# A change to a kernel

A Trainium2 kernel in raw Bass. Each change is traced through the code before it is run; then its result is given, and at the end why.

## The inputs

From the reference program:

~~~python
kernel_name = 'mk_adaln_attn_ffn_d2_seqx_r4_0cb072'
~~~

The reference program's inputs, by name, type and shape:

~~~text
x: float32 [8, 512, 256]
condB_tauraws: float32 [8]
cond_256: float32 [8, 64]
condB_bn2: float32 [8]
cond_1024: float32 [8, 256]
itok_B_0_7: int32 [8]
itok_B_0_6: int32 [8]
L0_cond_tau_ctx: float32 []
L0_cond_Wg: float32 [256, 512]
L0_cond_bg: float32 [256]
L0_cond_Wn1: float32 [64, 256]
L0_cond_bn1: float32 [64]
L0_cond_Wsoma: float32 [256, 256]
L0_cond_bsoma: float32 [256]
L0_cond_Wtemp: float32 [256, 256]
L0_cond_btemp: float32 [256]
L0_cond_Wout: float32 [256, 256]
L0_cond_gamma: float32 [256]
L0_cond_beta: float32 [256]
L0_attn_W_in: float32 [1024, 256]
L0_attn_conv_w: float32 [512, 1, 4]
L0_attn_conv_b: float32 [512]
L0_attn_W_x: float32 [96, 512]
L0_attn_W_dt: float32 [512, 64]
L0_attn_b_dt: float32 [512]
L0_attn_A_raw: float32 [16, 512]
L0_attn_D: float32 [512]
L0_attn_W_out: float32 [256, 512]
L0_cond2_weight: float32 [8, 256, 256]
L0_cond2_bias: float32 [8, 256]
L0_ffn_Wg: float32 [256, 8]
L0_ffn_bg: float32 [8]
L0_ffn_W1: float32 [8, 256, 512]
L0_ffn_b1: float32 [8, 512]
L0_ffn_W2: float32 [8, 512, 256]
L0_ffn_b2: float32 [8, 256]
L1_cond_wi: float32 [1024, 256]
L1_cond_wo: float32 [256, 1024]
L1_cond_common_wi_a: float32 [16, 256]
L1_cond_common_wi_b: float32 [1024, 16]
L1_cond_common_wo_a: float32 [16, 1024]
L1_cond_common_wo_b: float32 [256, 16]
L1_cond_experts_wi_a: float32 [8, 16, 256]
L1_cond_experts_wi_b: float32 [8, 1024, 16]
L1_cond_experts_wo_a: float32 [8, 16, 1024]
L1_cond_experts_wo_b: float32 [8, 256, 16]
L1_attn_Wq: float32 [512, 256]
L1_attn_Wk: float32 [512, 256]
L1_attn_Wv: float32 [2048, 256]
L1_cond2_down_w: float32 [8, 256, 128]
L1_cond2_down_b: float32 [8, 128]
L1_cond2_up_w: float32 [8, 128, 256]
L1_cond2_up_b: float32 [8, 256]
L1_cond2_ln_g: float32 [8, 256]
L1_cond2_ln_b: float32 [8, 256]
L1_ffn_Wg: float32 [256, 32]
L1_ffn_W1: float32 [32, 256, 128]
L1_ffn_W2: float32 [32, 128, 256]
L1_ffn_W3: float32 [32, 256, 128]
L1_ffn_Ws1: float32 [256, 256]
L1_ffn_Ws2: float32 [256, 256]
L1_ffn_Ws3: float32 [256, 256]
~~~

## The kernel

This version passes the check below. Parts that the changes do not touch are left out, as marked.

~~~python
from contextlib import ExitStack
import numpy as np
import concourse.bass as bass
from concourse import mybir
F32 = mybir.dt.float32
BF16 = mybir.dt.bfloat16
I32 = mybir.dt.int32
ALU = mybir.AluOpType
ACT = mybir.ActivationFunctionType
X = mybir.AxisListType.X
P = 128
B = 8
T = 512
TT = T // P
# ... lines 15 to 20 left out
NS = 16
# ... lines 22 to 26 left out
R = 16
NH, RH = 8, 64
E1, K1, H1 = 32, 4, 128
ES = 2
N = B * T
CAP = 4 * (B * T * K1) // E1
EPS = 1e-5
GATE_EPS = 1e-9
TEMP = 5.0
class Mixture:
    def __init__(self, experts, chosen, most):
        self.E, self.K = experts, chosen
        self.cap = most
        self.region = most
        tiles = N * chosen // P + experts
        self.tiles = (tiles + 3) // 4 * 4
        self.spare = experts * most
        self.none = self.spare + self.tiles * P
        self.places = self.none + P
        self.dropped = self.tiles * P
M0 = Mixture(E0, K0, N)
M1 = Mixture(E1, K1, CAP)
class Chain:
    def __init__(self, eng, sem):
        self.eng, self.sem, self.n = eng, sem, 0
    def step(self, ins):
        ins.then_inc(self.sem, 1)
        self.n += 1
    def all_but(self, k):
        if self.n > k:
            self.eng.wait_ge(self.sem, self.n - k)
    def link(self, ins):
        self.step(ins)
        self.eng.wait_ge(self.sem, self.n)
def build(nc, a, out):
    with ExitStack() as ctx:
        uses = {}
        def sb(name, shape, dt=F32, scope=ctx):
            uses[name] = uses.get(name, 0) + 1
            return scope.enter_context(nc.sbuf_tensor(f"{name}_{uses[name]}", shape, dt))
        sems = []
        def sem(name):
            s = ctx.enter_context(nc.semaphore(name))
            sems.append(s)
            return s
        ps = ctx.enter_context(nc.psum_tensor("ps", [P, 8, 512], F32))
        ident = sb("ident", [P, P])
        ones = sb("ones", [P, P])
        mean = sb("mean", [P, P])
        tri = sb("tri", [P, P])
        epst = sb("epst", [P, 1])
        zero_ids = sb("zero_ids", [P, M1.places // P], I32)
        zero_row = sb("zero_row", [1, D])
        off = sb("off", [P, E0 + E1])
        steps = sb("steps", [P, N // P])
# ... lines 82 to 87 stand in the diff
        y = sb("y", [P, DC, T])
        ids = sb("ids", [1, 2], I32)
        tab_e = sb("tab_e", [1, M1.tiles], I32)
        tab_r = sb("tab_r", [1, M1.tiles], I32)
        def dram(name, shape, dt=F32):
            return nc.dram_tensor(name, shape, dt).ap()
        for M, n in ((M0, "0"), (M1, "1")):
            M.rows = dram("rows" + n, [N, D])
            M.list = dram("list" + n, [M.places, 1], I32)
            M.outs = dram("outs" + n, [M.dropped + 1, D])
            M.place = dram("place" + n, [B, P, TT * M.K])
            M.weight = dram("weight" + n, [B, P, TT * M.K])
        x1d = dram("x1d", [B, P, DC, T])
        resd = dram("resd", [B, P, TT, D])
        masks = sem("masks_made")
        scratch = sem("scratch_cleared")
        with nc.Block() as block:
            @block.gpsimd
            def _(pool):
                for t, v in ((epst, EPS), (ones, 1.0), (mean, 1.0 / D), (ident, 0.0), (tri, 1.0), (carry, 0.0),
# ... lines 108 to 114 stand in the diff
                                   base=0, pattern=[[1, P]], channel_multiplier=-1).then_inc(masks, 1)
                small = dict(allow_small_or_imprecise_dtypes=True)
                pool.iota(off[:, 0:E0], pattern=[[M0.region, E0]], base=-1, channel_multiplier=0, **small).then_inc(masks, 1)
                pool.iota(off[:, E0:], pattern=[[M1.region, E1]], base=-1, channel_multiplier=0, **small).then_inc(masks, 1)
                pool.iota(steps[:, :], pattern=[[P, N // P]], base=0, channel_multiplier=0, **small).then_inc(masks, 1)
                pool.iota(tile_no[:, :], pattern=[[1, M1.tiles]], base=0, channel_multiplier=0, **small).then_inc(masks, 1)
                pool.iota(eno[:, :], pattern=[[1, E1]], base=0, channel_multiplier=0, **small).then_inc(masks, 1)
                pool.iota(tok[:, :], pattern=[[P, TT]], base=0, channel_multiplier=1, **small).then_inc(masks, 1)
            @block.sync
            def _(sp):
                sp.wait_ge(masks, 8)
                for M in (M0, M1):
                    sp.dma_start(M.list.rearrange("(p f) o -> p (f o)", p=P),
                                 zero_ids[:, 0:M.places // P]).then_inc(scratch, 16)
                    sp.dma_start(M.outs[M.dropped:M.dropped + 1, :], zero_row[:, :]).then_inc(scratch, 16)
                sp.wait_ge(scratch, 64)
        def load_first(st):
            def sb(name, shape, dt=F32):
                return st.enter_context(nc.sbuf_tensor("w_" + name, shape, dt))
            Wg = sb("Wg", [P, 4, D])
# ... lines 135 to 162 left out
            clear = sem("padding_cleared")
            su = sem("setup_step")
            exps = sem("setup_exps")
            with nc.Block() as block:
                @block.gpsimd
                def _(pool):
                    for t in (Wn2, Wdt, h1, dts, sel):
                        pool.memset(t[:], 0.0).then_inc(clear, 1)
                    for g in range(3):
                        pool.wait_ge(clear, 5 + g)
                        pool.affine_select(out=sel[:, :, :], in_=sel[:, :, :], compare_op=ALU.not_equal, fill=1.0,
                                           base=-32 * g, pattern=[[-1, 2 * NS], [0, P]],
                                           channel_multiplier=1).then_inc(clear, 1)
                @block.sync
                def _(sp):
                    for t, name in loads:
                        sp.dma_start(t if isinstance(t, bass.AP) else t[:], a[name]).then_inc(ld, 16)
                    sp.dma_start(tau[:, 0:NTR], a["tau"].partition_broadcast(P)).then_inc(ld, 16)
                    sp.dma_start(tau[:, NTR:NTR + 1], a["tau_ctx"].partition_broadcast(P)).then_inc(ld, 16)
                    sp.dma_start(bn2[:, :], a["bn2"].partition_broadcast(P)).then_inc(ld, 16)
                    sp.dma_start(bg0[:, :], a["bg0"].partition_broadcast(P)).then_inc(ld, 16)
                    sp.wait_ge(clear, 2)
                    sp.dma_start(Wn2[0:HN, :], a["Wn2"]).then_inc(ld, 16)
                    sp.dma_start(Wdt[0:DTR, :], a["Wdt"]).then_inc(ld, 16)
                    sp.wait_ge(ld, 16 * (len(loads) + 6))
                @block.scalar
                def _(act):
                    act.wait_ge(ld, 16 * (len(loads) + 6))
                    act.wait_ge(exps, 1)
                    act.activation(alpha[:, :], tau[:, :], ACT.Exp).then_inc(exps, 1)
                    act.activation(An[:, :, :], An[:, :, :], ACT.Exp).then_inc(exps, 1)
                    act.wait_ge(exps, 4)
                    act.activation(blend[:, :, :], blend[:, :, :], ACT.Exp).then_inc(exps, 1)
# ... lines 196 to 221 left out
        def load_second(st):
            def sb(name, shape, dt=F32):
                return st.enter_context(nc.sbuf_tensor("w_" + name, shape, dt))
# ... lines 225 to 230 left out
            Wg1 = sb("Wg1", [P, DC, E1])
            Wq = sb("Wq", [P, DC, NH * RH])
            Wk = sb("Wk", [P, DC, NH * RH])
            Wv = sb("Wv", [P, DC, NH * D])
            Wsh = sb("Wsh", [P, ES, 2 * DC * H1 + D])
            low = sb("low", [P, 2, T])
            ld = sem("second_weights_loaded")
            clear = sem("second_padding_cleared")
            with nc.Block() as block:
                @block.gpsimd
# ... lines 241 to 246 stand in the diff
                def _(sp):
                    for t, name in ((wi, "wi"), (wo, "wo"), (Ai[:, :, 0:R], "Aic"), (Ao[:, :, 0:R], "Aoc"), (Wg1, "Wg1"),
                                    (Wq, "Wq"), (Wk, "Wk"), (Wv, "Wv"), (Wsh, "Wsh")):
                        sp.dma_start(t if isinstance(t, bass.AP) else t[:], a[name]).then_inc(ld, 16)
                    sp.wait_ge(clear, 2)
                    sp.dma_start(Bi[0:R, :], a["Bic"]).then_inc(ld, 16)
                    sp.dma_start(Bo[0:R, :], a["Boc"]).then_inc(ld, 16)
                    sp.wait_ge(ld, 16 * 11)
            return wi, wo, Ai, Bi, Ao, Bo, Wg1, Wq, Wk, Wv, Wsh, low
        for M, n in ((M0, "first"), (M1, "second")):
            M.listed = sem(f"tokens_listed_{n}")
# ... lines 258 to 286 left out
        r_pl = sem("route_places_ready")
# ... lines 288 to 307 left out
        def product(pe, dst, pairs, done=None):
            for i, (lhsT, rhs) in enumerate(pairs):
                last = pe.matmul(dst, lhsT, rhs, start=(i == 0), stop=(i == len(pairs) - 1))
            if done is not None:
                last.then_inc(done, 1)
        def choose(dve, ch, gate_exp, logits, probs, tmp, srt, small, E, K):
            def wide(t):
                return t.unsqueeze(2).to_broadcast([P, TT, E])
            ch.link(dve.tensor_reduce(small[:, 0, :], logits, X, ALU.max))
            dve.tensor_tensor(probs, logits, wide(small[:, 0, :]), ALU.subtract).then_inc(gate_exp, 1)
            dve.wait_ge(gate_exp, 2)
            ch.link(dve.tensor_reduce(small[:, 1, :], probs, X, ALU.add))
            ch.link(dve.reciprocal(small[:, 1, :], small[:, 1, :]))
            ch.link(dve.tensor_tensor(probs, probs, wide(small[:, 1, :]), ALU.mult))
            for t in range(TT):
                ch.step(dve.max(srt[:, t, :], probs[:, t, :]))
            ch.all_but(0)
            kth = srt[:, :, K - 1:K].to_broadcast([P, TT, E])
            ch.link(dve.tensor_tensor(tmp[:, 0], probs, kth, ALU.is_gt))
            ch.link(dve.tensor_tensor(tmp[:, 1], probs, kth, ALU.is_equal))
            ch.link(dve.tensor_reduce(small[:, 2, :], tmp[:, 0], X, ALU.add))
            for t in range(TT):
# ... lines 330 to 335 stand in the diff
                soma = sb("soma", [P, DC, T], scope=st)
                wg = sb("wg", [P, DC, T], scope=st)
                gated = sb("gated", [P, DC, T], scope=st)
                mod = sb("mod", [P, NTR, T], scope=st)
                gm = sb("gm", [P, DC, T], scope=st)
                tr = sb("tr", [P, DC, T], scope=st)
                tempo = sb("tempo", [P, DC, T], scope=st)
                tg = sb("tg", [P, DC, T], scope=st)
                sg = sb("sg", [P, DC, T], scope=st)
                sq = sb("sq", [P, DC, T], scope=st)
                std = sb("std", [P, T], scope=st)
# ... lines 347 to 352 stand in the diff
                    @block.tensor
                    def _(pe):
                        pe.wait_ge(c_in, 16)
                        product(pe, ps[0:HN, 0, :], [(Wn1[:, k, :], x[:, k, :]) for k in range(DC)], c_h1)
                        for j in range(DC):
                            product(pe, ps[:, 1 + j, :], [(Wsoma[:, k, j * P:(j + 1) * P], x[:, k, :])
                                                          for k in range(DC)], c_soma)
                        pe.wait_ge(c_ctx, DC)
                        for j in range(DC):
                            product(pe, ps[:, 3 + j, :],
                                    [(Wg[:, k, j * P:(j + 1) * P], x[:, k, :]) for k in range(DC)]
# ... lines 364 to 565 left out
                        def _(act):
                            for n in range(NS):
                                if n >= 2:
                                    act.wait_ge(s_h, n - 1)
                                for j in range(JI):
                                    act.activation(dA[:, n % 2, j, :], dl[:, j, :], ACT.Exp,
                                                   scale=An[:, j, n:n + 1]).then_inc(s_da, 1)
# ... lines 573 to 619 left out
        def finish_choice(dve, ch, tmp, small, E, K):
            ch.link(dve.tensor_scalar(small[:, 2, :], small[:, 2, :], -1.0, float(K), ALU.mult, ALU.add))
            ch.link(dve.tensor_tensor(tmp[:, 2], tmp[:, 2], small[:, 2, :].unsqueeze(2).to_broadcast([P, TT, E]),
# ... lines 623 to 625 left out
        def subject_layer(b):
            with ExitStack() as st:
# ... lines 628 to 630 left out
                with nc.Block() as block:
                    @block.sync
                    def _(sp):
                        sp.dma_start(ids[0:1, 0:1], a["subject"][b]).then_inc(f_id, 16)
                        sp.wait_ge(f_id, 16)
                        subject = sp.value_load(ids[0:1, 0:1], min_val=0, max_val=7)
                        sp.dma_start(ws[:, :], a["Wsub"][subject]).then_inc(f_w, 16)
                        sp.dma_start(x1d[b], x[:, :, :]).then_inc(f_st, 16)
                        sp.wait_ge(f_st, 16)
                    @block.tensor
                    def _(pe):
                        pe.wait_ge(f_w, 16)
                        for j in range(DC):
                            product(pe, ps[:, j, :], [(wsub[:, k, j * P:(j + 1) * P], x[:, k, :]) for k in range(DC)],
                                    f_y)
                    @block.scalar
                    def _(act):
                        for j in range(DC):
                            act.wait_ge(f_y, j + 1)
                            act.activation(y[:, j, :], ps[:, j, :], ACT.Identity, bias=bsub[:, j:j + 1]).then_inc(f_ya, 1)
        def route(b, M, Wr, scale, bias=None, limit=False, renorm=False, shared=None):
            E, K = M.E, M.K
            base = off[:, 0:E0] if M is M0 else off[:, E0:]
            with ExitStack() as st:
                pb = sb("pb", [P, TT, E], scope=st)
                lg = sb("lg", [P, TT, E], scope=st)
                wgt = sb("wgt", [P, TT, E], scope=st)
                tmp = sb("tmp", [P, 3, TT, E], scope=st)
# ... lines 659 to 667 stand in the diff
                    hh = sb("hh", [P, ES, T], scope=st)
                    res = sb("res", [P, TT, D], scope=st)
                with nc.Block() as block:
                    @block.tensor
                    def _(pe):
                        for t in range(TT):
                            product(pe, ps[:, 6, t * E:(t + 1) * E], [(y[:, k, t * P:(t + 1) * P], Wr[:, k, :])
                                                                      for k in range(DC)], r_lg)
                        for t in range(TT):
                            for j in range(DC):
# ... lines 678 to 720 left out
                    def _(dve):
# ... lines 722 to 728 left out
                        choose(dve, ch, r_ex, logits, pb[:, :, :], tmp, srt, small, E, K)
                        finish_choice(dve, ch, tmp, small, E, K)
# ... lines 731 to 737 left out
                        if renorm:
                            ch.link(dve.tensor_reduce(small[:, 3, :], wgt[:, :, :], X, ALU.add))
                            ch.link(dve.tensor_scalar(small[:, 3, :], small[:, 3, :], GATE_EPS, None, ALU.add))
                            ch.link(dve.reciprocal(small[:, 3, :], small[:, 3, :]))
                            ch.link(dve.tensor_tensor(wgt[:, :, :], wgt[:, :, :],
                                                      small[:, 3, :].unsqueeze(2).to_broadcast([P, TT, E]), ALU.mult))
# ... lines 744 to 747 left out
                        ch.step(dve.tensor_tensor(carry[:, 0:E], carry[:, 0:E], ps[:, 7, TT * E:(TT + 1) * E], ALU.add))
                        if limit:
                            ch.link(dve.tensor_scalar(tmp[:, 2], tmp[:, 1], float(M.cap), None, ALU.is_le))
                            ch.link(dve.tensor_tensor(tmp[:, 0], tmp[:, 0], tmp[:, 2], ALU.mult))
                            ch.link(dve.tensor_tensor(wgt[:, :, :], wgt[:, :, :], tmp[:, 2], ALU.mult))
                        ch.link(dve.tensor_tensor(tmp[:, 1], tmp[:, 1], base.unsqueeze(1).to_broadcast([P, TT, E]),
                                                  ALU.add))
                        ch.link(dve.tensor_scalar(tmp[:, 1], tmp[:, 1], -1.0, float(M.none), ALU.mult, ALU.add))
                        ch.link(dve.tensor_tensor(tmp[:, 1], tmp[:, 1], tmp[:, 0], ALU.mult))
                        for t in range(TT):
# ... lines 758 to 765 stand in the diff
                            ch.link(dve.tensor_tensor(tmp[:, 2], tmp[:, 1], srt[:, :, k:k + 1].to_broadcast([P, TT, E]),
                                                      ALU.is_equal))
                            ch.link(dve.tensor_tensor(tmp[:, 2], tmp[:, 2], wgt[:, :, :], ALU.mult))
                            dve.tensor_reduce(pw[:, :, k], tmp[:, 2], X, ALU.add).then_inc(r_pl, 1)
                            dve.wait_ge(r_pl, k + 3)
                        if shared is not None:
                            dve.wait_ge(h_st, 2)
                            for i in range(2):
                                dve.wait_ge(h_dn, 2 * i + 2)
# ... lines 775 to 788 stand in the diff
                        sp.wait_ge(r_rd, 1)
                        sp.dma_start(M.rows.rearrange("(b t p) d -> b p t d", b=B, p=P)[b], rows[:, :, :]).then_inc(r_out, 16)
                        sp.wait_ge(r_pl, 2 + K)
                        sp.dma_start(M.place[b], pl[:, :, :].rearrange("p t k -> p (t k)")).then_inc(r_out, 16)
                        sp.dma_start(M.weight[b], pw[:, :, :].rearrange("p t k -> p (t k)")).then_inc(r_out, 16)
                        if shared is not None:
                            sp.wait_ge(h_acc, 2)
                            sp.dma_start(resd[b], res[:, :, :]).then_inc(r_out, 16)
                        sp.wait_ge(r_out, 16 * (4 if shared is not None else 3))
        def experts(M, wu, wd, wname, biases=None):
            E, NT = M.E, M.tiles
            width = wu.shape[3]
            JK = wd.shape[2]
            with ExitStack() as st:
# ... lines 803 to 807 left out
                idt = sb("idt", [P, 4], I32, scope=st)
                hold = sb("hold", [1, 1], scope=st)
                xg = sb("xg", [P, 4, D], scope=st)
                xT = sb("xT", [P, 2, D], scope=st)
                pre = sb("pre", [P, 2, width], scope=st)
                hd = sb("hd", [P, 2, JK * P], scope=st)
                hT = sb("hT", [P, 2, JK * P], scope=st)
                og = sb("og", [P, 4, D], scope=st)
                with nc.Block() as block:
                    @block.sync
                    def _(sp):
# ... lines 819 to 824 stand in the diff
                        J = M.region // P
                        ch.link(dve.tensor_tensor(cmpn[:, :, :], carry[:, 0:E].unsqueeze(2).to_broadcast([P, E, J]),
                                                  steps[:, 0:J].unsqueeze(1).to_broadcast([P, E, J]), ALU.is_gt))
                        ch.link(dve.tensor_reduce(nt[:, :], cmpn[:, :, :], X, ALU.add))
                        ch.link(dve.tensor_tensor_scan(ends[:, :], nt[:, :], nt[:, :], 0.0, ALU.add, ALU.max))
                        ch.link(dve.tensor_tensor(le[:, :, :], ends[0:1, :].unsqueeze(1).to_broadcast([1, NT, E]),
                                                  tile_no[0:1, 0:NT].unsqueeze(2).to_broadcast([1, NT, E]), ALU.is_le))
                        ch.link(dve.tensor_reduce(ti[:, 0, :], le[:, :, :], X, ALU.add))
                        ch.link(dve.tensor_tensor(le[:, :, :], le[:, :, :],
                                                  nt[0:1, :].unsqueeze(1).to_broadcast([1, NT, E]), ALU.mult))
                        ch.link(dve.tensor_reduce(ti[:, 1, :], le[:, :, :], X, ALU.add))
                        ch.link(dve.tensor_tensor(ti[:, 1, :], tile_no[0:1, 0:NT], ti[:, 1, :], ALU.subtract))
                        ch.link(dve.tensor_scalar(ti[:, 2, :], ti[:, 0, :], float(E), None, ALU.is_equal))
                        ch.link(dve.tensor_scalar(ti[:, 1, :], ti[:, 1, :], float(P), None, ALU.mult))
                        ch.link(dve.scalar_tensor_tensor(out=ti[:, 1, :], in0=ti[:, 0, :], scalar=float(M.region),
                                                         in1=ti[:, 1, :], op0=ALU.mult, op1=ALU.add))
                        ch.link(dve.tensor_tensor(ti[:, 0, :], ti[:, 0, :], ti[:, 2, :], ALU.subtract))
                        ch.step(dve.tensor_scalar(closer[:, 1:E], nt[:, 0:E - 1], float(P), -float(M.region),
# ... lines 843 to 845 left out
                        dve.tensor_copy(tab_r[:, 0:NT], ti[:, 1, :]).then_inc(t_tb, 1)
                def pipeline(eng, last, look, *stages):
# ... lines 848 to 867 left out
                        eng.wait_ge(s, value)
                def reader(eng, table, most):
                    regs = [eng.alloc_register(f"entry_{i}_{E}") for i in range(8)]
                    def look(k, low, high):
                        eng.reg_load(regs[4 + low:4 + high], table[0:1, bass.ds(k + low, high - low)])
                        return {o: eng.snap(regs[4 + o], min_val=0, max_val=most)
                                for o in range(low, high)}
                    return look
                gated = biases is None
                up_read = e_hid if gated else e_pre
# ... lines 878 to 890 stand in the diff
                    def _(pool):
                        def gather(t, r, s, _):
                            pool.wait_ge(e_id[s], r * 16 + 16)
                            reuse(pool, e_tx, t - 3)
                            pool.wait_ge(e_hold, t + 1)
                            pool.tensor_tensor(hold[:, :], hold[:, :], hold[:, :], ALU.mult).then_inc(e_hold, 1)
                            pool.indirect_dma_start(xg[:, s, :], None, M.rows,
                                                    bass.IndirectOffsetOnAxis(idt[:, s:s + 1], 0)).then_inc(M.gathered[s], 16)
                        pool.memset(hold[:, :], 0.0).then_inc(e_hold, 1)
                        pipeline(pool, 0, None, (0, gather))
                    @block.tensor
                    def _(pe):
# ... lines 903 to 925 left out
                        pipeline(pe, 4, reader(pe, tab_e, E - 1), (0, turn_rows), (1, up), (3, turn_hidden), (4, down))
                    @block.scalar
                    def _(act):
# ... lines 929 to 944 left out
                        pipeline(act, 3, None, (0, copy_rows), (1, silu if gated else gelu), (3, copy_hidden))
                    @block.vector
                    def _(dve):
# ... lines 948 to 965 left out
                        pipeline(dve, 4, None if gated else reader(dve, tab_e, E - 1), (1, gate if gated else add_bias), (4, finish))
        def rows_of(dve, ch, M, places, past, shift):
            shape = [P, TT * M.K, M.E]
            base = off[:, 0:E0] if M is M0 else off[:, E0:]
            ch.link(dve.tensor_tensor(past[:, :, :], places.unsqueeze(2).to_broadcast(shape),
                                      base.unsqueeze(1).to_broadcast(shape), ALU.is_gt))
# ... lines 972 to 974 left out
            ch.link(dve.tensor_tensor(shift[:, :], shift[:, :], places, ALU.add))
            ch.link(dve.tensor_scalar(shift[:, :], shift[:, :], float(M.dropped), None, ALU.min))
        def combine_first(b):
            M = M0
            with ExitStack() as st:
                pl = sb("qpl", [P, TT, M.K], scope=st)
                past = sb("qpast", [P, TT * M.K, M.E], scope=st)
                shift = sb("qshift", [P, TT * M.K], scope=st)
                row = sb("qrow", [P, TT, M.K], I32, scope=st)
                pw = sb("qpw", [P, TT, M.K], scope=st)
                rg = sb("qrg", [P, TT, M.K, D], scope=st)
                acc = sb("qacc", [P, TT, D], scope=st)
                with nc.Block() as block:
                    @block.sync
                    def _(sp):
                        sp.dma_start(pl[:, :, :].rearrange("p t k -> p (t k)"), M.place[b]).then_inc(q_pl, 16)
                        sp.dma_start(pw[:, :, :].rearrange("p t k -> p (t k)"), M.weight[b]).then_inc(q_ld, 16)
                        sp.dma_start(x[:, :, :], x1d[b]).then_inc(q_ld, 16)
                        sp.dma_start(ids[0:1, 0:1], a["subject"][b]).then_inc(q_ld, 16)
                    @block.gpsimd
                    def _(pool):
                        pool.wait_ge(q_row, 1)
                        for t in range(TT):
                            for k in range(M.K):
                                pool.indirect_dma_start(rg[:, t, k, :], None, M.outs,
                                                        bass.IndirectOffsetOnAxis(row[:, t, k:k + 1], 0)).then_inc(M.fetched[t], 16)
                    @block.vector
                    def _(dve):
                        ch = Chain(dve, q_st)
                        dve.wait_ge(q_pl, 16)
                        rows_of(dve, ch, M, pl[:, :, :].rearrange("p t k -> p (t k)"), past, shift)
                        dve.tensor_copy(row[:, :, :].rearrange("p t k -> p (t k)"), shift[:, :]).then_inc(q_row, 1)
                        dve.wait_ge(q_ld, 48)
                        for t in range(TT):
                            dve.wait_ge(M.fetched[t], b * (16 * M.K) + 16 * M.K)
                            ch.link(dve.tensor_scalar(acc[:, t, :], rg[:, t, 0, :], pw[:, t, 0:1], None, ALU.mult))
                            dve.scalar_tensor_tensor(out=acc[:, t, :], in0=rg[:, t, 1, :], scalar=pw[:, t, 1:2],
# ... lines 1012 to 1016 left out
                    def _(pe):
                        for t in range(TT):
                            pe.wait_ge(q_acc, t + 1)
                            for j in range(DC):
                                pe.transpose(ps[:, j, t * P:(t + 1) * P], acc[:, t, j * P:(j + 1) * P],
                                             ident[:, :]).then_inc(q_tr, 1)
        def combine_second(b):
            M = M1
            with ExitStack() as st:
                pl = sb("qpl", [P, TT, M.K], scope=st)
                past = sb("qpast", [P, TT * M.K, M.E], scope=st)
                shift = sb("qshift", [P, TT * M.K], scope=st)
                row = sb("qrow", [P, TT, M.K], I32, scope=st)
                pw = sb("qpw", [P, TT, M.K], scope=st)
                rg = sb("qrg", [P, TT, M.K, D], scope=st)
                acc = sb("qacc", [P, TT, D], scope=st)
                with nc.Block() as block:
                    @block.sync
                    def _(sp):
                        sp.dma_start(pl[:, :, :].rearrange("p t k -> p (t k)"), M.place[b]).then_inc(q_pl, 16)
                        sp.dma_start(pw[:, :, :].rearrange("p t k -> p (t k)"), M.weight[b]).then_inc(q_ld, 16)
                        sp.dma_start(acc[:, :, :], resd[b]).then_inc(q_ld, 16)
                        sp.wait_ge(q_acc, TT)
                        sp.dma_start(out.rearrange("b (t p) d -> b p t d", p=P)[b], acc[:, :, :]).then_inc(q_st, 16)
                        sp.wait_ge(q_st, 16)
                    @block.gpsimd
                    def _(pool):
                        pool.wait_ge(q_row, 1)
                        for t in range(TT):
                            for k in range(M.K):
                                pool.indirect_dma_start(rg[:, t, k, :], None, M.outs,
                                                        bass.IndirectOffsetOnAxis(row[:, t, k:k + 1], 0)).then_inc(M.fetched[t], 16)
                    @block.vector
                    def _(dve):
                        ch = Chain(dve, q_tr)
                        dve.wait_ge(q_pl, 16)
                        rows_of(dve, ch, M, pl[:, :, :].rearrange("p t k -> p (t k)"), past, shift)
                        dve.tensor_copy(row[:, :, :].rearrange("p t k -> p (t k)"), shift[:, :]).then_inc(q_row, 1)
                        dve.wait_ge(q_ld, 32)
                        for t in range(TT):
                            dve.wait_ge(M.fetched[t], b * (16 * M.K) + 16 * M.K)
                            for k in range(M.K):
                                ins = dve.scalar_tensor_tensor(out=acc[:, t, :], in0=rg[:, t, k, :],
                                                               scalar=pw[:, t, k:k + 1], in1=acc[:, t, :],
                                                               op0=ALU.mult, op1=ALU.add)
                                if k < M.K - 1:
                                    ch.link(ins)
                                else:
                                    ins.then_inc(q_acc, 1)
        def lora_feed_forward(b):
# ... lines 1067 to 1072 stand in the diff
                        sp.dma_start(Ai[:, :, R:2 * R], a["Aie"][subject]).then_inc(l_w, 16)
                        sp.dma_start(Bi[R:2 * R, :], a["Bie"][subject]).then_inc(l_w, 16)
                        sp.dma_start(Ao[:, :, R:2 * R], a["Aoe"][subject]).then_inc(l_w, 16)
                        sp.dma_start(Bo[R:2 * R, :], a["Boe"][subject]).then_inc(l_w, 16)
                    @block.tensor
                    def _(pe):
                        pe.wait_ge(l_w, 64)
                        product(pe, ps[0:2 * R, 0, :], [(Ai[:, k, :], x[:, k, :]) for k in range(DC)], l_lo)
                        pe.wait_ge(l_lc, 1)
                        for f in range(JF):
                            if f == 7:
# ... lines 1084 to 1113 left out
                    def _(pool):
                        for h in range(NH):
                            o = RH * (1 - h % 2)
                            pool.memset(Qz[o:o + RH, h, :], 0.0).then_inc(a_z, 1)
# ... lines 1118 to 1138 left out
                    def _(act):
                        for h in range(NH):
                            o = RH * (h % 2)
                            act.wait_ge(a_pj, h // 2 + 1)
                            act.activation(Qz[o:o + RH, h, :], ps[o:o + RH, h // 2, :], ACT.Copy).then_inc(a_ea, 1)
                        for i in range(0, 4 * TT, 2):
                            t, n = i // 4, i % 4
                            act.wait_ge(a_pj, NH + i + 1)
                            act.activation(V[:, t, n * 512:(n + 1) * 512], ps[:, i % 8, :], ACT.Copy).then_inc(a_ea, 1)
                    @block.vector
                    def _(dve):
                        for j in range(NH // 2):
                            dve.wait_ge(a_pj, NH // 2 + j + 1)
                            dve.tensor_copy(Kt[:, j, :], ps[:, 4 + j, :]).then_inc(a_ev, 1)
                        for i in range(1, 4 * TT, 2):
                            t, n = i // 4, i % 4
                            dve.wait_ge(a_pj, NH + i + 1)
                            dve.tensor_copy(V[:, t, n * 512:(n + 1) * 512], ps[:, i % 8, :]).then_inc(a_ev, 1)
# ... lines 1157 to 1251 left out
        def adapter(b):
            with ExitStack() as st:
# ... lines 1254 to 1264 left out
                with nc.Block() as block:
                    @block.sync
                    def _(sp):
                        sp.dma_start(ids[0:1, 1:2], a["profile"][b]).then_inc(d_id, 16)
                        sp.wait_ge(d_id, 16)
                        profile = sp.value_load(ids[0:1, 1:2], min_val=0, max_val=7)
                        sp.dma_start(wa[:, :], a["Wad"][profile]).then_inc(d_w, 16)
                    @block.tensor
                    def _(pe):
                        pe.wait_ge(d_w, 16)
                        product(pe, ps[:, 0, :], [(down[:, k, :], x[:, k, :]) for k in range(DC)], d_z)
                        pe.wait_ge(d_za, 1)
                        for j in range(DC):
                            product(pe, ps[:, 1 + j, :], [(up[:, j * P:(j + 1) * P], z[:, :])], d_u)
                        pe.wait_ge(d_y, DC)
                        product(pe, ps[:, 3, :], [(mean[:, :], yy[:, k, :]) for k in range(DC)], d_mn)
                        pe.wait_ge(d_sq, DC)
                        product(pe, ps[:, 4, :], [(mean[:, :], sq[:, k, :]) for k in range(DC)], d_var)
                    @block.scalar
                    def _(act):
                        act.wait_ge(d_z, 1)
                        act.activation(z[:, :], ps[:, 0, :], ACT.Relu, bias=bd).then_inc(d_za, 1)
                        for j in range(DC):
                            act.wait_ge(d_yc, j + 1)
                            act.activation(sq[:, j, :], yc[:, j, :], ACT.Square).then_inc(d_sq, 1)
                        act.wait_ge(d_var, 1)
                        act.activation(sd[:, :], ps[:, 4, :], ACT.Sqrt, bias=epst[:, :]).then_inc(d_sd, 1)
# ... lines 1292 to 1315 left out
                def _(sp):
                    sp.sem_clear(range(sems[loop_sems.start].num, sems[loop_sems.stop - 1].num + 1))
        with ExitStack() as st:
# ... lines 1319 to 1323 left out
            with nc.Fori(0, B) as b:
# ... lines 1325 to 1327 left out
                route(b, M0, Wg0, 1.0 / TEMP, bias=bg0[:, :], renorm=True)
                clear_semaphores()
        with ExitStack() as st:
# ... lines 1331 to 1334 left out
            experts(M0, W0u, W0d, [(W0u[:, :, :, :], a["W0u"]), (W0d[:, :, :, :], a["W0d"]),
# ... lines 1336 to 1339 left out
        with ExitStack() as st:
            wi, wo, Ai, Bi, Ao, Bo, Wg1, Wq, Wk, Wv, Wsh, low = load_second(st)
            with nc.Fori(0, B) as b:
# ... lines 1343 to 1346 left out
                route(b, M1, Wg1, 1.0, limit=True, shared=Wsh)
                clear_semaphores()
        with ExitStack() as st:
            W1u = sb("W1u", [P, E1, DC, 2 * H1], scope=st)
            W1d = sb("W1d", [P, E1, 1, D], scope=st)
            experts(M1, W1u, W1d, [(W1u[:, :, :, :], a["W1u"]), (W1d[:, :, :, :], a["W1d"])])
            clear_semaphores()
        with nc.Fori(0, B) as b:
# ... lines 1355 to 1361 left out
def arrays_of(i):
# ... lines 1363 to 1365 left out
    h = {
        "x": g["x"].transpose(0, 2, 1).reshape(B, DC, P, T).transpose(0, 2, 1, 3),
# ... lines 1368 to 1388 left out
        "subject": g["itok_B_0_7"].reshape(B, 1, 1), "profile": g["itok_B_0_6"].reshape(B, 1, 1),
# ... lines 1390 to 1397 left out
        "W1d": g["L1_ffn_W2"].transpose(1, 0, 2).reshape(P, E1, 1, D),
# ... lines 1399 to 1402 left out
def kernel(**inputs):
# ... lines 1404 to 1409 left out
    out = nc.dram_tensor("out", (B, T, D), F32, kind="ExternalOutput").ap()
# ... lines 1411 to 1413 left out
~~~

## The check

Each version is built for the chip and then run in the instruction-level simulator with its race detector on. The run must end, and the outputs must be finite and agree with the reference within bounds. A version can fail by a data race, a semaphore race, a deadlock, NaN or inf, wrong values, a read of memory that it has not written, or a refusal by the build. The simulator fills memory that was never written with NaN and refuses most reads of bytes that still belong to an earlier tile.

## Change 1, to the kernel above

~~~diff
--- before.py
+++ after.py
@@ -42,7 +42,7 @@
         self.tiles = (tiles + 3) // 4 * 4
         self.spare = experts * most
         self.none = self.spare + self.tiles * P
-        self.places = self.none + P
+        self.places = self.none + P * TT * K1
         self.dropped = self.tiles * P
 M0 = Mixture(E0, K0, N)
 M1 = Mixture(E1, K1, CAP)
@@ -80,8 +80,10 @@
         off = sb("off", [P, E0 + E1])
         steps = sb("steps", [P, N // P])
         tile_no = sb("tile_no", [P, M1.tiles])
-        eno = sb("eno", [P, E1])
+        own = sb("own", [P, TT, K1])
         tok = sb("tok", [P, TT])
+        new_tok = sb("new_tok", [P, TT], I32)
+        new_pl = sb("new_pl", [P, TT, K1], I32)
         closer = sb("closer", [P, E1])
         carry = sb("carry", [P, E1])
         x = sb("x", [P, DC, T])
@@ -108,17 +110,20 @@
                              (zero_row, 0.0)):
                     pool.memset(t[:], v).then_inc(masks, 1)
                 pool.memset(zero_ids[:], 0).then_inc(masks, 1)
-                pool.wait_ge(masks, 8)
+                pool.memset(new_tok[:], 0).then_inc(masks, 1)
+                pool.wait_ge(masks, 9)
                 pool.affine_select(out=ident[:, :], in_=ident[:, :], compare_op=ALU.not_equal, fill=1.0,
                                    base=0, pattern=[[-1, P]], channel_multiplier=1).then_inc(masks, 1)
                 pool.affine_select(out=tri[:, :], in_=tri[:, :], compare_op=ALU.is_ge, fill=0.0,
                                    base=0, pattern=[[1, P]], channel_multiplier=-1).then_inc(masks, 1)
+                pairs = dict(pattern=[[K1, TT], [1, K1]], channel_multiplier=TT * K1)
+                pool.iota(new_pl[:, :, :], base=M0.none, **pairs).then_inc(masks, 1)
                 small = dict(allow_small_or_imprecise_dtypes=True)
                 pool.iota(off[:, 0:E0], pattern=[[M0.region, E0]], base=-1, channel_multiplier=0, **small).then_inc(masks, 1)
                 pool.iota(off[:, E0:], pattern=[[M1.region, E1]], base=-1, channel_multiplier=0, **small).then_inc(masks, 1)
                 pool.iota(steps[:, :], pattern=[[P, N // P]], base=0, channel_multiplier=0, **small).then_inc(masks, 1)
                 pool.iota(tile_no[:, :], pattern=[[1, M1.tiles]], base=0, channel_multiplier=0, **small).then_inc(masks, 1)
-                pool.iota(eno[:, :], pattern=[[1, E1]], base=0, channel_multiplier=0, **small).then_inc(masks, 1)
+                pool.iota(own[:, :, :], base=0, **pairs, **small).then_inc(masks, 1)
                 pool.iota(tok[:, :], pattern=[[P, TT]], base=0, channel_multiplier=1, **small).then_inc(masks, 1)
             @block.sync
             def _(sp):
@@ -241,6 +246,8 @@
                 def _(pool):
                     for t in (Bi, Bo, low, carry):
                         pool.memset(t[:], 0.0).then_inc(clear, 1)
+                    pool.iota(new_pl[:, :, :], pattern=[[K1, TT], [1, K1]], base=M1.none,
+                              channel_multiplier=TT * K1).then_inc(clear, 1)
                     pool.iota(tok[:, :], pattern=[[P, TT]], base=0, channel_multiplier=1,
                               allow_small_or_imprecise_dtypes=True).then_inc(clear, 1)
                 @block.sync
@@ -330,6 +337,12 @@
                 ch.step(dve.tensor_tensor_scan(tmp[:, 2, t, :], tmp[:, 1, t, :], tmp[:, 1, t, :], 0.0,
                                                ALU.add, ALU.max))
             ch.all_but(0)
+        def list_tokens(pool, M, row):
+            for t in range(TT):
+                for k in range(M.K):
+                    pool.indirect_dma_start(M.list, bass.IndirectOffsetOnAxis(new_pl[:, t, k:k + 1], 0),
+                                            new_tok[:, t:t + 1], None).then_inc(M.listed, 16)
+            pool.wait_ge(M.listed, row * (16 * TT * M.K) + 16 * TT * M.K)
         def conditioner(b):
             with ExitStack() as st:
                 cx = sb("cx", [P, DC, T], scope=st)
@@ -347,6 +360,9 @@
                 rstd = sb("rstd", [P, T], scope=st)
                 MODB = [5, 6, 7, 0]
                 with nc.Block() as block:
+                    @block.gpsimd
+                    def _(pool):
+                        list_tokens(pool, M0, b)
                     @block.sync
                     def _(sp):
                         sp.dma_start(x[:, :, :], a["x"][b]).then_inc(c_in, 16)
@@ -659,9 +675,7 @@
                 srt = sb("srt", [P, TT, 8], scope=st)
                 small = sb("small", [P, 4, TT], scope=st)
                 pl = sb("pl", [P, TT, K], scope=st)
-                pli = sb("pli", [P, TT, K], I32, scope=st)
                 pw = sb("pw", [P, TT, K], scope=st)
-                toki = sb("toki", [P, TT], I32, scope=st)
                 rows = sb("rows", [P, TT, D], scope=st)
                 if shared is not None:
                     si = sb("si", [P, ES, T], scope=st)
@@ -758,8 +772,10 @@
                             ch.step(dve.max(srt[:, t, :], tmp[:, 1, t, :]))
                         ch.all_but(0)
                         ch.link(dve.tensor_scalar(pl[:, :, :], srt[:, :, 0:K], -1.0, float(M.none), ALU.mult, ALU.add))
-                        dve.tensor_copy(toki[:, :], tok[:, :]).then_inc(r_pl, 1)
-                        dve.tensor_copy(pli[:, :, :], pl[:, :, :]).then_inc(r_pl, 1)
+                        dve.tensor_copy(new_tok[:, :], tok[:, :]).then_inc(r_pl, 1)
+                        ch.link(dve.scalar_tensor_tensor(out=pw[:, :, :], in0=pl[:, :, :], scalar=float(M.none),
+                                                         in1=own[:, :, 0:K], op0=ALU.is_equal, op1=ALU.mult))
+                        dve.tensor_tensor(new_pl[:, :, 0:K], pl[:, :, :], pw[:, :, :], ALU.add).then_inc(r_pl, 1)
                         dve.wait_ge(r_pl, 1)
                         ch.step(dve.tensor_scalar(tok[:, :], tok[:, :], float(T), None, ALU.add))
                         for k in range(K):
@@ -775,14 +791,6 @@
                                 dve.tensor_tensor(res[:, 2 * i:2 * i + 2, :], res[:, 2 * i:2 * i + 2, :],
                                                   ps[:, 4 + i, :].rearrange("p (t d) -> p t d", t=2),
                                                   ALU.add).then_inc(h_acc, 1)
-                    @block.gpsimd
-                    def _(pool):
-                        pool.wait_ge(r_pl, 2)
-                        for t in range(TT):
-                            for k in range(K):
-                                pool.indirect_dma_start(M.list, bass.IndirectOffsetOnAxis(pli[:, t, k:k + 1], 0),
-                                                        toki[:, t:t + 1], None).then_inc(M.listed, 16)
-                        pool.wait_ge(M.listed, b * (16 * TT * K) + 16 * TT * K)
                     @block.sync
                     def _(sp):
                         sp.wait_ge(r_ra, 1)
@@ -819,6 +827,9 @@
                         for dst, src in wname:
                             sp.dma_start(dst, src).then_inc(t_ld, 16)
                         sp.wait_ge(t_ld, 16 * len(wname))
+                    @block.gpsimd
+                    def _(pool):
+                        list_tokens(pool, M, B)
                     @block.vector
                     def _(dve):
                         ch = Chain(dve, t_st)
@@ -878,13 +889,14 @@
                 with nc.Block() as block:
                     @block.sync
                     def _(sp):
-                        def load(t, r, s, row):
+                        def load(t, r, s, _):
                             reuse(sp, M.gathered[s], r * 16)
+                            row = sp.value_load(tab_r[0:1, bass.ds(t, 1)], min_val=0, max_val=M.none - P)
                             sp.dma_start(idt[:, s:s + 1], M.list[bass.ds(row, P), :]).then_inc(e_id[s], 16)
                         def store(t, r, s, _):
                             sp.wait_ge(e_od, t + 1)
                             sp.dma_start(M.outs[bass.ds(t * P, P), :], og[:, s, :]).then_inc(e_o[s], 16)
-                        pipeline(sp, 8, reader(sp, tab_r, M.none - P), (0, load), (8, store))
+                        pipeline(sp, 8, None, (0, load), (8, store))
                         for s in range(4):
                             sp.wait_ge(e_o[s], 16 * (NT // 4))
                     @block.gpsimd
@@ -1067,6 +1079,9 @@
             with ExitStack() as st:
                 hid = sb("lhid", [P, JF, T], scope=st)
                 with nc.Block() as block:
+                    @block.gpsimd
+                    def _(pool):
+                        list_tokens(pool, M1, b)
                     @block.sync
                     def _(sp):
                         subject = sp.value_load(ids[0:1, 0:1], min_val=0, max_val=7)
~~~

### Trace

1. Hunks in order.
- `places` grows from `none + P` to `none + P*TT*K1`, which touches `M.list` and `zero_ids`.
- `eno` goes; `own`, `new_tok` and `new_pl` arrive as permanent SBUF tensors.
- Setup gains one memset, `wait_ge(masks, 9)` and two iotas.
- `load_second` gains an iota on `new_pl`.
- `list_tokens` is added and called in `conditioner`, the first block of `experts`, and `lora_feed_forward`.
- `route` loses `pli`, `toki` and its gpsimd block, and computes `new_pl` through `pw`.
- `load` in `experts` reads `tab_r` by `sp.value_load` in place of the reader.

2. Sizes. For M1, CAP = 4*16384//32 = 2048 and spare = 65536. Tiles = 128+32 = 160, so none = 65536+20480 = 86016. Places = 86016+2048 = 88064, and 88064/128 = 688 columns exactly. `zero_ids` is `[P, M1.places // P]`, and M0 grew by the same 2048, so its slice fits wherever it fitted before. The fill of `M.list` reaches every new row. Permanent growth is 60 bytes (`zero_ids`) plus 64+16+64 minus 128, about 76 bytes per partition. The total cannot be formed, and `route` gives two tensors back.

3. Setup counts. The loop has seven memsets (epst, ones, mean, ident, tri, carry, zero_row), `zero_ids` is the eighth and `new_tok` the ninth. Pool waits for 9 before the `affine_select` on `ident` and `tri`, so both are filled by then. SP still waits for 8. Can the ninth increment arrive in place of `zero_ids`' one? The Trainium skill (GPSIMD Engine Reference) says each core begins N+1 only after its own share of N, and an instruction completes when all eight cores are done. The `new_tok` memset therefore cannot complete before the `zero_ids` one, and 8 means the first eight.

4. Iotas. `own` = 16p + 4t + k: 0 at the start, 16*64+4*2+1 = 1033 in the middle, 2032+12+3 = 2047 at the end. `new_pl` is the same plus `M0.none`, in int32. `own` is fp32 with the permission flag. The pattern `[[4,4],[1,4]]` matches `[TT, K1]`. The largest index, none+2047, equals places-1, inside `M.list`. No Pool instruction in that run reads another's output without the wait.

5. Is `eno` still named? No printed line uses it after the diff. Lines left out cannot be searched; a use there would be a name error at build.

6. Who writes the bytes of the first listing? Loop 1 at b=0: `new_pl` comes from setup, `new_tok` from the memset, both in an earlier block. The DMAs write 0 to none+own. Experts read `M.list[row:row+P]` with row at most none-P, so those rows are never used. At b=1 the call lists batch 0, at b=7 batch 6, and `experts` with row=B lists batch 7. Every batch is listed once.

7. Semaphore values for M0, taking K0=2 as `combine_first` shows: 8 DMAs, 128 per call. b=0 waits 128, b=4 waits 640, b=7 waits 1024, and B=8 waits 1152 after nine calls. M1: 256 per call, ending at 2304. The old code also used absolute `b*` targets across `clear_semaphores()`. `M.listed` is not shown inside the cleared range, though the line defining `loop_sems` is left out. Every wait is for the full sum of everything issued, so no partial DMA count can meet it.

8. The handover to M1. `load_second` runs after `experts(M0)`, whose first block waits out the last listing. Its iota on `new_pl` with base `M1.none` thus overwrites nothing in use. `new_tok` still holds batch 7's tokens, and the dummy call in `lora_feed_forward` at b=0 writes these beyond none: defined, unread values. `sp.wait_ge(clear, 2)` concerns Bi and Bo, still the first two increments on Pool. The iota comes fifth.

9. `route`, dataflow. `pl` is linked before its reads. `new_tok` copies `tok` (r_pl 1). The linked instruction gives pw = (pl == none)*own, and then `new_pl = pl + pw` (r_pl 2). Placed token: pw = 0, so the place is unchanged. Dropped token: srt = 0, pl = none exactly, place none+own, unique per (p,t,k). For M0, `own[:, :, 0:K]` keeps two columns, still distinct. All values stay below 2^24, so the fp32 sum converts to int32 exactly. Operands are SBUF fp32 at matching `[P,TT,K]` shapes, one immediate scalar, no accumulation.

10. Does a later write hit `pw` or `tok` too early? `tok` is updated after `wait_ge(r_pl, 1)`, which covers its reader. `pw[:, :, 0]` is rewritten by `tensor_reduce` while `new_pl`'s add read `pw` without a wait naming it. Between them stand the `tok` step and two `ch.link` calls on `tmp[:, 2]`. Each link waits for an instruction issued after the add. The Trainium skill (VectorE: DVE Perf Modes) warns that DRAIN does not secure read-after-write; here the hazard is write-after-read, and the engine is strict FIFO. Completion of a later DVE instruction is waited on before the reduce issues, so the add's reads are past. RAW of `pw` into the add is closed by its own link.

11. `r_pl` afterwards: 2, then 3 after k=0, up to 2+K. `dve.wait_ge(r_pl, k + 3)` and SP's `2 + K` still match. The removed Pool block owned the only `r_pl >= 2` wait and the `M.listed` wait, now moved. `place` and `weight` DMAs read `pl`, which is unchanged, and final `pw`.

12. Can DVE overwrite `new_tok` or `new_pl` while a listing DMA reads them? `list_tokens` ends with Pool waiting for full completion, inside the block of `conditioner` or `lora_feed_forward`. `route` is a later block in the same iteration. The next listing is in a later block again. DRAM writes to the same spare row from two calls are separated by the same wait.

13. `experts`. The listing finishes in the first block; `load` reads `M.list` in the second. `tab_r` is also written in the first. `load` at t=0 reads entry 0, at t=80 entry 80, at t=NT-1 the last. The bound none-P equals spare+(tiles-1)*P. `store` already uses `bass.ds(t * P, P)`, so `t` is usable in an index, and other pipelines pass `None` for look. The body of `pipeline` is left out, so how many times `value_load` is traced, and how many SP registers it takes, cannot be counted. This is a residual build risk.

14. Weighing: counts, bounds, values and orders agree on every printed line. The riskiest new access is the rewrite of `pw` behind the add into `new_pl`, closed by the two `ch.link` calls on `tmp[:, 2]` before the reduce. Next come SP register use in `load` and an unseen use of `eno`. The forecast is that the version should build, run and match.

Verdict before the run: it passes the check (chance of passing: 80 in 100).

### Result

The version passed the check.

## Why change 1 passed

A near version failed with a data race:

~~~text
RaceCondition: Single-core race (core 0)
WRITE(list0) without proper synchronization with prior op WRITE(list0) that updates tokens_listed_first to 16, but this WRITE only waited on tokens_listed_first >= 0. Both are SDMA packets (numbered per (queue, engine) ring, over the whole run, in the order their producers registered them): prior is packets on SWDGE queue 0 (qPoolDynamic) engines 0,1,2,3,4,5,6,7,8,9,10,11,12,13,14,15 (#0 on engine 0); current is packets on SWDGE queue 0 (qPoolDynamic) engines 0,1,2,3,4,5,6,7,8,9,10,11,12,13,14,15 (#1 on engine 0): the two DMAs spray these bytes over their engines differently (or the simulator  [cut]
[cut]
~~~

From that version to this one:

~~~diff
--- before.py
+++ after.py
@@ -43,5 +43,5 @@
         self.spare = experts * most
         self.none = self.spare + self.tiles * P
-        self.places = self.none + P
+        self.places = self.none + P * TT * K1
         self.dropped = self.tiles * P
 M0 = Mixture(E0, K0, N)
@@ -81,5 +81,5 @@
         steps = sb("steps", [P, N // P])
         tile_no = sb("tile_no", [P, M1.tiles])
-        eno = sb("eno", [P, E1])
+        own = sb("own", [P, TT, K1])
         tok = sb("tok", [P, TT])
         new_tok = sb("new_tok", [P, TT], I32)
@@ -112,10 +112,11 @@
                 pool.memset(zero_ids[:], 0).then_inc(masks, 1)
                 pool.memset(new_tok[:], 0).then_inc(masks, 1)
-                pool.memset(new_pl[:], M0.none).then_inc(masks, 1)
-                pool.wait_ge(masks, 10)
+                pool.wait_ge(masks, 9)
                 pool.affine_select(out=ident[:, :], in_=ident[:, :], compare_op=ALU.not_equal, fill=1.0,
                                    base=0, pattern=[[-1, P]], channel_multiplier=1).then_inc(masks, 1)
                 pool.affine_select(out=tri[:, :], in_=tri[:, :], compare_op=ALU.is_ge, fill=0.0,
                                    base=0, pattern=[[1, P]], channel_multiplier=-1).then_inc(masks, 1)
+                pairs = dict(pattern=[[K1, TT], [1, K1]], channel_multiplier=TT * K1)
+                pool.iota(new_pl[:, :, :], base=M0.none, **pairs).then_inc(masks, 1)
                 small = dict(allow_small_or_imprecise_dtypes=True)
                 pool.iota(off[:, 0:E0], pattern=[[M0.region, E0]], base=-1, channel_multiplier=0, **small).then_inc(masks, 1)
@@ -123,5 +124,5 @@
                 pool.iota(steps[:, :], pattern=[[P, N // P]], base=0, channel_multiplier=0, **small).then_inc(masks, 1)
                 pool.iota(tile_no[:, :], pattern=[[1, M1.tiles]], base=0, channel_multiplier=0, **small).then_inc(masks, 1)
-                pool.iota(eno[:, :], pattern=[[1, E1]], base=0, channel_multiplier=0, **small).then_inc(masks, 1)
+                pool.iota(own[:, :, :], base=0, **pairs, **small).then_inc(masks, 1)
                 pool.iota(tok[:, :], pattern=[[P, TT]], base=0, channel_multiplier=1, **small).then_inc(masks, 1)
             @block.sync
@@ -246,5 +247,6 @@
                     for t in (Bi, Bo, low, carry):
                         pool.memset(t[:], 0.0).then_inc(clear, 1)
-                    pool.memset(new_pl[:], M1.none).then_inc(clear, 1)
+                    pool.iota(new_pl[:, :, :], pattern=[[K1, TT], [1, K1]], base=M1.none,
+                              channel_multiplier=TT * K1).then_inc(clear, 1)
                     pool.iota(tok[:, :], pattern=[[P, TT]], base=0, channel_multiplier=1,
                               allow_small_or_imprecise_dtypes=True).then_inc(clear, 1)
@@ -772,5 +774,7 @@
                         ch.link(dve.tensor_scalar(pl[:, :, :], srt[:, :, 0:K], -1.0, float(M.none), ALU.mult, ALU.add))
                         dve.tensor_copy(new_tok[:, :], tok[:, :]).then_inc(r_pl, 1)
-                        dve.tensor_copy(new_pl[:, :, 0:K], pl[:, :, :]).then_inc(r_pl, 1)
+                        ch.link(dve.scalar_tensor_tensor(out=pw[:, :, :], in0=pl[:, :, :], scalar=float(M.none),
+                                                         in1=own[:, :, 0:K], op0=ALU.is_equal, op1=ALU.mult))
+                        dve.tensor_tensor(new_pl[:, :, 0:K], pl[:, :, :], pw[:, :, :], ALU.add).then_inc(r_pl, 1)
                         dve.wait_ge(r_pl, 1)
                         ch.step(dve.tensor_scalar(tok[:, :], tok[:, :], float(T), None, ALU.add))
~~~

The weak spot is the listing of tokens not yet placed. `list_tokens` issues `TT*M.K` scatters on Pool with no wait between them and waits once at the end. Two of them may therefore be in flight together and must not name the same row of `M.list`.

This version gives each pair its own row. `pool.iota(new_pl[:, :, :], base=M0.none, **pairs)` yields none + 16p + 4t + k, and `self.none + P * TT * K1` makes room for all 2048 offsets, 0 to 2047. In `route`, a dropped pair has `pl` equal to none, so `pw` becomes `own` and the sum is again distinct. The M1 iota does the same for the second mixture.

The near version filled `new_pl` with `M0.none`, so the call at b=0 sent every element of every scatter to one row. Its message names two writes of `list0`, packets #0 and #1, the second having waited only for `tokens_listed_first >= 0`. The prior write is the one that takes `tokens_listed_first` to 16, and only `list_tokens` on M0 raises that semaphore, so they are the first two scatters of the call at b=0.

The rule that two DMAs on one queue are unordered comes from the DMA page, and so does the rule that indices within one scatter must be unique. Before the change M0 was listed only after routing, without `limit`, and no dummy call existed. Whether M1 drops pairs in the test is not printed.

On a chip. No chip run of this version is shown, and a pass in the simulator leaves that open.

The trace in hindsight. Step 9 holds the deciding fact, "unique per (p,t,k)", and step 6 the dummy rows. Neither asks whether the unwaited scatters of one call can overlap, and step 12 checks only reads of `new_tok` and `new_pl` against later overwrites and writes to one spare row from two different calls. Step 14 then ranks the rewrite of `pw` as riskiest, which is not where the near version broke.

Step 2 is false at "M0 grew by the same 2048": P was replaced by 2048, so `places` grew by 1920, matching its own 60 bytes of `zero_ids`.

The pass settles the open doubts on `eno` in unseen lines (step 5), on the cleared range (step 7) and on `value_load` inside `pipeline` (step 13), as far as build and simulator go. These steps rested on left-out lines.

To carry over. When a change makes a batch of unwaited indirect scatters run on placeholder indices, check that every element of every scatter names a different destination row, even if those rows are never read, and that the destination is large enough for them.
